# A change to a kernel

A Trainium2 kernel in Tile for eight cores. Each change is traced through the code before it is run; then its result is given, and at the end why.

## The inputs

From the reference program:

~~~python
kernel_name = 'mk_cond_seq_d1_seqx_r2_4a9d24'
~~~

The reference program's inputs, by name, type and shape, before any split over the cores:

~~~text
x: bfloat16 [2, 2048, 512]
cond_1024: bfloat16 [2, 512]
L0_cond_w_scale: bfloat16 [512, 512]
L0_cond_w_offset: bfloat16 [512, 512]
L0_cond_wq: bfloat16 [512, 512]
L0_cond_wk: bfloat16 [512, 512]
L0_cond_wv: bfloat16 [512, 512]
L0_cond_wo: bfloat16 [512, 512]
L0_cond_mlp_ln_scale: bfloat16 [512]
L0_cond_w1: bfloat16 [512, 2048]
L0_cond_w2: bfloat16 [2048, 512]
~~~

## The kernel

This version passes the check below. Parts that the changes do not touch are left out, as marked.

~~~python
import numpy as np
from concourse import mybir
import concourse.bass as bass
AF = mybir.ActivationFunctionType
OP = mybir.AluOpType
AX = mybir.AxisListType
f32 = mybir.dt.float32
bf16 = mybir.dt.bfloat16
f16 = mybir.dt.float16
L, D, NH, KD, MLP = 2048, 512, 16, 32, 2048
NT = L // 128
NCH = 4
SC = float(1.0 / np.sqrt(512.0))
SHIFT = 70.0
VS = 2.0 ** -10
EPS = 1e-5
GROUPS = [list(range(8))]
LAG = 3
PAIRS = {1, 3, 5, 7, 9, 11, 24, 37} | {32 * c + d for c in (1, 2) for d in (8, 15, 18, 21, 24, 27, 29, 31, 33)} | {96 + d for d in (8, 15, 19, 23, 27)}
LAST = ((0, 256), (256, 384), (384, 512))
LO, HI = 2.0 ** -112, 1e34
def input_shard_spec():
    return {}
def _rope_tables():
    inv = (10000.0 ** (-np.arange(0, KD, 2, dtype=np.float32) / KD)).astype(np.float32)
    ang = np.arange(L, dtype=np.float32)[:, None] * inv[None, :]
    c, s = np.cos(ang), np.sin(ang)
    cos = np.tile(np.repeat(c, 2, axis=1).T, (4, 1))
    sin = np.tile(np.stack([-s, s], axis=2).reshape(L, KD).T, (4, 1))
    tab = np.stack([cos, sin], axis=1).astype(np.float16)
    return np.ascontiguousarray(tab.reshape(128, 2, NCH, 512).transpose(2, 0, 1, 3))
def _exact_path(tc, ins, out, rope_dram, ident_dram, mask_dram):
    nc = tc.nc
# ... lines 34 to 39 left out
    ):
        ident = cp.tile([128, 128], f16, name="xident")
        nc.sync.dma_start(ident[:], ident_dram[:, :])
        identb = cp.tile([128, 128], bf16, name="xidentb")
        nc.vector.tensor_copy(identb[:], ident[:])
        mask = cp.tile([128, 4], f32, name="xmask")
        nc.sync.dma_start(mask[:], mask_dram[:, :])
        nhalf = cp.tile([128, 1], f32, name="xnhalf")
        nc.vector.memset(nhalf[:], -0.5)
        lnw = cp.tile([128, 4], bf16, name="xlnw")
        nc.sync.dma_start(lnw[:], ins["L0_cond_mlp_ln_scale"][:].rearrange("(k p) -> p k", p=128))
        hT = cp.tile([128, 4, L], f16, name="xhT")
        qk = [cp.tile([128, 4, L], f16, name=f"xqk{m}") for m in range(2)]
        Vx = cp.tile([128, NT, 512], bf16, name="xV")
        qm = cp.tile([128, L], f16, name="xqm")
        yall = hT[:].rearrange("p k l -> p (k l)").rearrange("p (t c) -> p t c", c=512)
        def stats(xin):
            st = wp.tile([128, 6], f32, name="xst", tag="xst")
            nc.vector.bn_stats(st[:], xin)
            mv = wp.tile([128, 2], f32, name="xmv", tag="xmv")
            nc.vector.bn_aggr(mv[:], st[:])
            ve = wp.tile([128, 1], f32, name="xve", tag="xve")
            nc.vector.tensor_scalar(ve[:], mv[:, 1:2], EPS, None, OP.add)
            rs = wp.tile([128, 1], f32, name="xrs", tag="xrs")
            nc.gpsimd.tensor_tensor(rs[:], ve[:], nhalf[:], OP.pow)
            return mv, rs
        def transposed(src, idt, dt, dst):
            tp = pp.tile([128, 4, 128], dt, name="xtp", tag="xb", bufs=2)
            for k in range(4):
                nc.tensor.transpose(tp[:, k, :], src[:, 128 * k:128 * k + 128], idt[:])
            nc.vector.tensor_copy(dst, tp[:])
        with tc.For_i(0, 2) as bb:
            xb = x[bass.ds(bb, 1), :, :].rearrange("o l d -> (o l) d")
            condT = wp.tile([128, 4], bf16, name="xcond", tag="xcond")
            nc.sync.dma_start(condT[:], cond[bass.ds(bb, 1), :].rearrange("o (k p) -> p (o k)", p=128))
            mods = []
            for nm in ("L0_cond_w_scale", "L0_cond_w_offset"):
                w = wp.tile([128, 4, 512], bf16, name="xwm", tag="xwm")
                nc.sync.dma_start(w[:], wv3(nm))
                ps = pp.tile([128, 512], f32, name="xps", tag="xa", bufs=2)
                cb_ = wp.tile([128, 4, 128], bf16, name="xcb", tag="xcb")
                nc.vector.tensor_copy(cb_[:], condT[:].unsqueeze(2).to_broadcast([128, 4, 128]))
                for k in range(4):
                    nc.tensor.matmul(ps[:], cb_[:, k, :], w[:, k, :], start=(k == 0), stop=(k == 3))
                md = wp.tile([128, 512], f32, name="xmd", tag=f"xmd{len(mods)}", bufs=1)
                nc.vector.tensor_copy(md[:], ps[:])
                mods.append(md)
            with tc.For_i(0, NT) as t:
                xt = wp.tile([128, 512], bf16, name="xxt", tag="xxt")
                nc.sync.dma_start(xt[:], xb[bass.ds(t * 128, 128), :])
                mv, rs = stats(xt[:])
                h = wp.tile([128, 512], f32, name="xh", tag="xh")
                nc.vector.tensor_scalar(h[:], xt[:], mv[:, 0:1], rs[:], OP.subtract, OP.mult)
                nc.vector.tensor_tensor(h[:], h[:], mods[0][:], OP.mult)
                h16 = wp.tile([128, 512], f16, name="xh16", tag="xh16")
                nc.vector.tensor_tensor(h16[:], h[:], mods[1][:], OP.add)
                transposed(h16, ident, f16, hT[:, :, bass.ds(t * 128, 128)])
            for m, nm in enumerate(("L0_cond_wq", "L0_cond_wk")):
                w = wp.tile([128, 4, 512], bf16, name="xwm", tag="xwm")
                nc.sync.dma_start(w[:], wv3(nm))
                wB = wp.tile([128, 4, 512], bf16, name="xwB", tag="xwB", bufs=1)
# ... lines 101 to 103 left out
                with tc.For_i(0, NCH) as j:
                    rp = wp.tile([128, 2, 512], f16, name="xrp", tag="xrp")
                    nc.sync.dma_start(rp[:], rope_dram[bass.ds(j, 1), :, :, :].rearrange("o p a f -> (o p) a f"))
                    for cb in range(4):
                        ts = []
                        for i, ww in enumerate((w, wB)):
                            ps = pp.tile([128, 512], f32, name="xps", tag="xa", bufs=2)
                            for k in range(4):
                                nc.tensor.matmul(ps[:], ww[:, k, 128 * cb:128 * cb + 128], hT[:, k, bass.ds(j * 512, 512)], start=(k == 0), stop=(k == 3))
                            tt = wp.tile([128, 512], f32, name="xtt", tag=f"xtt{i}")
                            nc.vector.tensor_tensor(tt[:], ps[:], rp[:, i, :], OP.mult)
                            ts.append(tt)
                        nc.vector.tensor_tensor(qk[m][:, cb, bass.ds(j * 512, 512)], ts[0][:], ts[1][:], OP.add)
            w = wp.tile([128, 4, 512], bf16, name="xwm", tag="xwm")
            nc.sync.dma_start(w[:], wv3("L0_cond_wv"))
            with tc.For_i(0, NT) as t:
                ps = pp.tile([128, 512], f32, name="xps", tag="xa", bufs=2)
                for k in range(4):
                    nc.tensor.matmul(ps[:], hT[:, k, bass.ds(t * 128, 128)], w[:, k, :], start=(k == 0), stop=(k == 3))
                nc.vector.tensor_copy(Vx[:, bass.ds(t, 1), :].rearrange("p o c -> p (o c)"), ps[:])
            with tc.For_i(0, 4) as cb:
                with tc.For_i(0, 4) as hh:
                    mk = wp.tile([128, 1], f32, name="xmk", tag="xmk")
                    nc.vector.tensor_copy(mk[:], mask[:, bass.ds(hh, 1)])
                    nc.vector.tensor_scalar(qm[:], qk[0][:, bass.ds(cb, 1), :].rearrange("p o l -> p (o l)"), mk[:], None, OP.mult)
                    with tc.For_i(0, NT) as qt:
                        S = pp.tile([128, L], f32, name="xS", tag="xS", bufs=1)
                        for j in range(4):
                            nc.tensor.matmul(S[:, 512 * j:512 * j + 512], qm[:, bass.ds(qt * 128, 128)],
                                             qk[1][:, bass.ds(cb, 1), 512 * j:512 * j + 512].rearrange("p o l -> p (o l)"), start=True, stop=True)
                        mx = wp.tile([128, 1], f32, name="xmx", tag="xmx")
                        nc.vector.reduce_max(mx[:], S[:], axis=AX.X)
                        nm_ = wp.tile([128, 1], f32, name="xnm", tag="xnm")
                        nc.vector.tensor_scalar(nm_[:], mx[:], -SC, None, OP.mult)
                        P = wp.tile([128, L], bf16, name="xP", tag="xP")
                        sm = wp.tile([128, 1], f32, name="xsm", tag="xsm")
                        nc.scalar.activation(P[:], S[:], AF.Exp, bias=nm_[:], scale=SC, accum_out=sm[:])
                        PT = wp.tile([128, 16, 128], bf16, name="xPT", tag="xPT")
                        for q4 in range(4):
                            transposed(P[:, 512 * q4:512 * q4 + 512], identb, bf16, PT[:, 4 * q4:4 * q4 + 4, :])
                        yp = pp.tile([128, 512], f32, name="xps", tag="xa", bufs=2)
                        for kt in range(NT):
                            nc.tensor.matmul(yp[:, 0:32], PT[:, kt, :], Vx[:, kt, bass.ds(cb * 128 + hh * 32, 32)], start=(kt == 0), stop=(kt == NT - 1))
                        rc = wp.tile([128, 1], f32, name="xrc", tag="xrc")
                        nc.vector.reciprocal(rc[:], sm[:])
                        nc.vector.tensor_scalar(yall[:, bass.ds(qt, 1), bass.ds(cb * 128 + hh * 32, 32)].rearrange("p o c -> p (o c)"),
                                                yp[:, 0:32], rc[:], None, OP.mult)
            wo = wp.tile([128, 4, 512], bf16, name="xwm", tag="xwm")
            nc.sync.dma_start(wo[:], wv3("L0_cond_wo"))
            w1 = cp.tile([128, 4, MLP], bf16, name="xw1")
            nc.sync.dma_start(w1[:], wv3("L0_cond_w1"))
            w2 = cp.tile([128, 16, 512], bf16, name="xw2")
            nc.sync.dma_start(w2[:], wv3("L0_cond_w2"))
            with tc.For_i(0, NT) as t:
                xt = wp.tile([128, 512], bf16, name="xxt", tag="xxt")
                nc.sync.dma_start(xt[:], xb[bass.ds(t * 128, 128), :])
                yT = wp.tile([128, 4, 128], f16, name="xyT", tag="xyT")
                transposed(yall[:, bass.ds(t, 1), :].rearrange("p o c -> p (o c)"), ident, f16, yT[:])
                ps = pp.tile([128, 512], f32, name="xps", tag="xa", bufs=2)
                for k in range(4):
                    nc.tensor.matmul(ps[:], yT[:, k, :], wo[:, k, :], start=(k == 0), stop=(k == 3))
                x1 = wp.tile([128, 512], f32, name="xx1", tag="xx1")
                nc.vector.tensor_tensor(x1[:], ps[:], xt[:], OP.add)
                mv, rs = stats(x1[:])
                h16 = wp.tile([128, 512], f16, name="xh16", tag="xh16")
                nc.vector.tensor_scalar(h16[:], x1[:], mv[:, 0:1], rs[:], OP.subtract, OP.mult)
                h2T = wp.tile([128, 4, 128], f16, name="xh2T", tag="xh2T")
                transposed(h16, ident, f16, h2T[:])
                nc.vector.tensor_tensor(h2T[:], h2T[:], lnw[:].unsqueeze(2).to_broadcast([128, 4, 128]), OP.mult)
                H = pp.tile([128, L], f32, name="xS", tag="xS", bufs=1)
                for m in range(16):
                    for k in range(4):
                        nc.tensor.matmul(H[:, 128 * m:128 * m + 128], w1[:, k, 128 * m:128 * m + 128], h2T[:, k, :], start=(k == 0), stop=(k == 3))
                G = wp.tile([128, 16, 128], f16, name="xG", tag="xG")
                nc.scalar.activation(G[:].rearrange("p a b -> p (a b)"), H[:], AF.Gelu_apprx_tanh)
                ps = pp.tile([128, 512], f32, name="xps", tag="xa", bufs=2)
                for m in range(16):
                    nc.tensor.matmul(ps[:], G[:, m, :], w2[:, m, :], start=(m == 0), stop=(m == 15))
                ot = wp.tile([128, 512], bf16, name="xot", tag="xot")
                nc.vector.tensor_tensor(ot[:], ps[:], x1[:], OP.add)
                nc.sync.dma_start(out[bass.ds(bb, 1), bass.ds(t * 128, 128), :].rearrange("o t d -> (o t) d"), ot[:])
def kernel(tc, ins, outs):
# ... lines 186 to 194 left out
    with tc.sbuf_pool(name="flagp", bufs=1) as fp:
        bad = fp.tile([1, 1], mybir.dt.int32, name="bad")
# ... lines 197 to 200 left out
def _fast_path(tc, ins, out, rope_dram, ident_dram, pid, b, g, bad):
# ... lines 202 to 207 left out
    ):
        ident = cp.tile([128, 128], f16, name="ident")
        condT = cp.tile([128, 4], bf16, name="condT")
        wsc = cp.tile([128, 4, 512], bf16, name="wsc")
        wof = cp.tile([128, 4, 512], bf16, name="wof")
        wraw = cp.tile([128, 4, 3, 128], bf16, name="wraw")
        wpB = cp.tile([128, 4, 2, 128], bf16, name="wpB")
        WA = cp.tile([128, 4, 2, 128], f16, name="WA")
        WP = [cp.tile([128, 4, 2, 128], f16, name=f"WP{h}") for h in range(2)]
        WV = cp.tile([128, 4, 128], f16, name="WV")
        xT0 = cp.tile([128, 8, 1, 4, 64], f16, name="xT0")
        xT13 = cp.tile([128, 3, 4, 8, 64], f16, name="xT13")
        xT = [[xT0[:, :, 0, k, :] for k in range(4)]] + [[xT13[:, j, k, :, :] for k in range(4)] for j in range(3)]
        rope = [cp.tile([128, 2, 512], f16, name=f"rope{j}") for j in range(4)]
        qT = [cp.tile([128, 2, 512], f16, name=f"qT{j}") for j in range(4)]
        kT = [cp.tile([128, 2, 512], f16, name=f"kT{j}") for j in range(4)]
        V = [[cp.tile([128, 4, 2, 33], bf16, name=f"V{j}{p}") for p in range(2)] for j in range(4)]
        wo = cp.tile([128, 4, 512], bf16, name="wo")
        w1 = cp.tile([128, 4, MLP], bf16, name="w1")
        w2 = cp.tile([128, 16, 512], bf16, name="w2")
        lnw = cp.tile([128, 4], bf16, name="lnw")
        xres0 = cp.tile([128, 512], bf16, name="xres0")
        xres13 = cp.tile([128, 3, 512], bf16, name="xres13")
        xres = [xres0[:]] + [xres13[:, j, :] for j in range(3)]
        nhalf = cp.tile([128, 4], f32, name="nhalf")
        sane = cp.tile([128, 8], f32, name="sane")
        ones = cp.tile([128, 1], f16, name="ones")
        mpad = [cp.tile([128, 2, 4, 128], f16, name=f"mpad{j}") for j in range(2)]
        mx = cp.tile([128, NCH, 2, 4, 2], f32, name="mx")
        xo = x[:, :, :].rearrange("b (c r t) d -> b c (r t) d", c=NCH, r=8)
        wr = lambda nm: ins[nm][:, bass.ds(g * 128, 128)].rearrange("(k p) c -> p k c", p=128)
        state = {}
        def open_exchange(*dsts):
            cm = tc.collective(replica_groups=GROUPS, shared_outs=list(dsts), sems=len(dsts))
            state["cm"] = [cm, cm.__enter__(), list(dsts), 0]
        def run_exchange(out_ap, in_ap, **kw):
            cm, cc, dsts, n = state["cm"]
            inc = cc.remote_dma_broadcast_einops(out_ap, in_ap, remote_sem=cc.sems[n], **kw)
            cc.wait_inc(cc.sems[n], inc, acquire=[dsts[n]])
            state["cm"][3] += 1
            if n == len(dsts) - 1:
                cm.__exit__(None, None, None)
        ET = mybir.EngineType
# ... lines 251 to 264 left out
        def loads_late():
            nc.sync.dma_start(rope[0][:], rope_dram[0])
            nc.sync.dma_start(wraw[:, :, 2, :], wr("L0_cond_wv"))
            for j in range(1, 4):
                nc.sync.dma_start(rope[j][:], rope_dram[j])
        w2v = ins["L0_cond_w2"][:, :].rearrange("(k p) c -> p k c", p=128)
        def load_wo():
            nc.sync.dma_start(lnw[:], ins["L0_cond_mlp_ln_scale"][:].rearrange("(k p) -> p k", p=128))
            nc.sync.dma_start(wo[:], ins["L0_cond_wo"][:, :].rearrange("(k p) c -> p k c", p=128))
        def load_w1(k):
            nc.sync.dma_start(w1[:, k, :], ins["L0_cond_w1"][128 * k:128 * k + 128, :])
        def load_w2(k):
            nc.sync.dma_start(w2[:, 4 * k:4 * k + 4, :], w2v[:, 4 * k:4 * k + 4, :])
# ... lines 278 to 284 left out
        warm = wp.tile([128, 128], f16, name="warm", tag="warm", bufs=1)
# ... lines 286 to 289 left out
        def swap_pairs(m):
            for h in range(2):
                nc.gpsimd.tensor_copy(wpB[:, :, m, :].rearrange("p k (i h) -> p k i h", h=2)[:, :, :, h],
                                      wraw[:, :, m, :].rearrange("p k (i h) -> p k i h", h=2)[:, :, :, 1 - h])
        def ln_stats(xin):
            st = wp.tile([128, 6], f32, name="st", tag="st", bufs=4)
            nc.vector.bn_stats(st[:], xin)
            mv = wp.tile([128, 2], f32, name="mv", tag="mv", bufs=4)
            nc.vector.bn_aggr(mv[:], st[:])
            ve = wp.tile([128, 1], f32, name="ve", tag="ve", bufs=4)
            nc.vector.tensor_scalar(ve[:], mv[:, 1:2], EPS, None, OP.add)
            rs = wp.tile([128, 1], f32, name="rs", tag="rs", bufs=4)
            nc.gpsimd.tensor_tensor(rs[:], ve[:], nhalf[:, 0:1], OP.pow)
            return mv, rs
        def ln_apply(xin, h2, mv, rs):
            nc.vector.tensor_scalar(h2, xin, mv[:, 0:1], rs[:], OP.subtract, OP.mult)
        def share_norm(c, mvrs):
            xh = wp.tile([128, 512], f16, name="xh", tag="xh", bufs=4)
            ln_apply(xres[c], xh[:], *mvrs)
            return xh
        def send_tile(n):
            return wp.tile([128, 4, 2, n, 4, 64], f16, name="send", tag=f"send{n}", bufs=1)
        def share_tr(xh, bb, tp):
            for k in range(4):
                nc.tensor.transpose(tp[:, k, :], xh[64 * bb:64 * bb + 64, 128 * k:128 * k + 128], ident[64 * bb:64 * bb + 64, 64 * bb:64 * bb + 64])
        def share_one(send, i, xh, bb, cpy):
            tp = pp.tile([128, 4, 64], f16, name="tp", tag="S", bufs=3)
            share_tr(xh, bb, tp)
            cpy(send[:, :, bb, i, :, :], tp[:].unsqueeze(1).to_broadcast([128, 4, 4, 64]))
        def share_both(send, i, xh, cpy):
            tp = pp.tile([128, 2, 4, 4, 64], f16, name="tp", tag="S", bufs=3)
            for bb in range(2):
                share_tr(xh, bb, tp[:, bb, 0, :, :])
            cpy(send[:, :, :, i, :, :].rearrange("p d b k t -> p b d (k t)"),
                tp[:, :, 0, :, :].rearrange("p b k t -> p b (k t)").unsqueeze(2).to_broadcast([128, 2, 4, 256]))
        def share_trigger(i, dst, send):
            if i == 0:
                return xcc.remote_dma_broadcast_einops(dst[:].rearrange("p r c k t -> p r (c k t)"), send[:].rearrange("p d b c k t -> p (d b) (c k t)"),
                                                       remote_sem=xcc.sems[i], rearrange="R p S f -> S p R f")
            return xcc.remote_dma_broadcast_einops(dst[:].rearrange("p c k r t -> p (c k) r t"), send[:].rearrange("p d b c k t -> p (d b) (c k) t"),
                                                   remote_sem=xcc.sems[i], rearrange="R p S q t -> S p q R t")
        def proj_mm(m, j, w, dst):
            for k in range(4):
                nc.tensor.matmul(dst, w[:, k, m, :], xT[j][k], start=(k == 0), stop=(k == 3))
        def rtiles():
            t1 = wp.tile([128, 512], f16, name="t1", tag="t1", bufs=3)
            t2 = wp.tile([128, 512], f16, name="t2", tag="t2", bufs=3)
            return t1, t2
        def rope_half(m, j, h, src, dst):
            nc.vector.scalar_tensor_tensor(dst[:], src, cc_[:, 2 * h + m:2 * h + m + 1], rope[j][:, h, :], OP.add, OP.mult)
        def pad_add(eng, dst, t1, t2, p):
            for jj in range(2):
                h = 2 * p + jj
                eng.tensor_tensor(dst[64 * jj:64 * jj + 32, p, :], t1[32 * h:32 * h + 32, :], t2[32 * h:32 * h + 32, :], OP.add)
        def pad_dma(eng, dst, t1, t2):
            r = wp.tile([128, 512], f16, name="rr", tag="rr", bufs=2)
            eng.tensor_tensor(r[:], t1[:], t2[:], OP.add)
            for h in range(4):
                nc.sync.dma_start(dst[64 * (h % 2):64 * (h % 2) + 32, h // 2, :], r[32 * h:32 * h + 32, :])
        def vproj(j, p, tag="m", bufs=1):
            vp = pp.tile([128, 4, 2, 32], f32, name="vp", tag=tag, bufs=bufs)
# ... lines 351 to 361 left out
        wps = pp.tile([128, 128], f32, name="wps", tag="m", bufs=1)
        def dummy(n):
            for i in range(n):
                nc.tensor.matmul(wps[:], warm[:], warm[:], start=True, stop=True)
# ... lines 366 to 380 left out
        mv3 = wp.tile([128, 3, 2], f32, name="mv3", tag="mv3", bufs=1)
        sts = []
        for j in range(1, 4):
            st = wp.tile([128, 6], f32, name="st", tag="st", bufs=4)
# ... lines 385 to 388 left out
        ve3 = wp.tile([128, 3], f32, name="ve3", tag="ve3", bufs=1)
        nc.vector.tensor_scalar(ve3[:], mv3[:, :, 1], EPS, None, OP.add)
        rs3 = wp.tile([128, 3], f32, name="rs3", tag="rs3", bufs=1)
        nc.gpsimd.tensor_tensor(rs3[:], ve3[:], nhalf[:, 0:3], OP.pow)
        dummy(34)
        modp = pp.tile([128, 8], f32, name="modp", tag="acc", bufs=1)
# ... lines 395 to 399 left out
        scl = cp.tile([128, 4], f32, name="scl")
        nc.vector.tensor_copy(scl[:], modp[:, 0:4])
        def scale_pairs(h, ks=range(4)):
            for k in ks:
                nc.vector.tensor_scalar(WP[h][:, k, :, :].rearrange("q p (m c) -> q m p c", m=2),
                                        (wraw[:, k, 0:2, :], wpB[:, k, :, :])[h].rearrange("q m (p c) -> q m p c", p=2), scl[:, k:k + 1], None, OP.mult)
        scale_pairs(0)
        xh = []
        for j in range(1, 4):
            t = wp.tile([128, 512], f16, name="xh", tag="xh", bufs=4)
            ln_apply(xres[j], t[:], mv3[:, j - 1, :], rs3[:, j - 1:j])
            xh.append(t)
        share_both(snd13, 0, xh[0], act_cp)
        modo = pp.tile([128, 8], f32, name="modo", tag="acc", bufs=1)
# ... lines 414 to 417 left out
        ofs = cp.tile([128, 4], f16, name="ofs")
        nc.vector.tensor_copy(ofs[:], modo[:, 0:4])
        scale_pairs(1, (0, 1))
        cps = pp.tile([128, 8], f32, name="cps", tag="acc", bufs=1)
# ... lines 422 to 424 left out
        cc_ = cp.tile([128, 8], f32, name="cc")
# ... lines 426 to 430 left out
        tp2 = pp.tile([128, 2, 4, 4, 64], f16, name="tp", tag="S", bufs=3)
        for bb in range(2):
            share_tr(xh[1], bb, tp2[:, bb, 0, :, :])
        dve_cp(snd13[:, :, :, 1, :, :].rearrange("p d b k t -> p b d (k t)"),
               tp2[:, :, 0, :, :].rearrange("p b k t -> p b (k t)").unsqueeze(2).to_broadcast([128, 2, 4, 256]))
        share_both(snd13, 2, xh[2], act_cp)
        inc13 = share_trigger(1, xT13, snd13)
        def scale_rest(ms, ks=range(4)):
            for m in ms:
                for k in ks:
                    nc.gpsimd.tensor_scalar(WV[:, k, :] if m == 2 else WA[:, k, m, :], wraw[:, k, m, :], scl[:, k:k + 1], None, OP.mult)
        scale_rest((2,), (0, 1))
        xcc.wait_inc(xcc.sems[0], inc0, acquire=[xT0[:]])
        dummy(6)
        def pair_mm(S, p, h):
            for k in range(4):
                nc.tensor.matmul(S, WP[h][:, k, p, :], xT[0][k], start=(k == 0), stop=(k == 3))
        def pair_pad(p, t1, t2):
            for m in range(2):
                for jj in range(2):
                    src_ = slice(64 * m + 32 * jj, 64 * m + 32 * jj + 32)
                    eng = nc.gpsimd if p == 0 and m == 0 and jj == 0 else nc.vector
                    eng.tensor_tensor((qT, kT)[m][0][64 * jj:64 * jj + 32, p, :], t1[src_, :], t2[src_, :], OP.add)
        SA = pp.tile([128, 512], f32, name="SA", tag="acc", bufs=1)
        SB = pp.tile([128, 2, 512], f32, name="S", tag="S", bufs=3)
        pair_mm(SA[:], 0, 0)
        pair_mm(SB[:, 0, :], 0, 1)
        t1, t2 = rtiles()
        nc.vector.scalar_tensor_tensor(t1[:], SA[:], cc_[:, 4:5], rope[0][:, 0, :], OP.add, OP.mult)
        nc.vector.scalar_tensor_tensor(t2[:], SB[:, 0, :], cc_[:, 5:6], rope[0][:, 1, :], OP.add, OP.mult)
        pair_pad(0, t1, t2)
        scale_rest((2,), (2, 3))
        scale_rest((1, 0))
        def submax(c, p, t):
            qs = slice(128 * t, 128 * t + 128)
            S = pp.tile([128, 2, 512], f32, name="S", tag="S", bufs=3)
            for h in range(2):
                nc.tensor.matmul(S[:, h, :], qT[c][64 * h:64 * h + 64, p, qs], kT[0][64 * h:64 * h + 64, p, :], start=True, stop=True)
            nc.vector.reduce_max(mx[:, c, p, t, :], S[:], axis=AX.X)
        def max_col(c, p):
            nc.vector.tensor_scalar(mpad[c % 2][:, p, :, 32::64], mx[:, c, p, :, :], -1.0, -SHIFT / SC, OP.mult, OP.add)
        def max_add(c, p, tag="m"):
            tq = pp.tile([128, 4, 128], f16, name="tq", tag=tag, bufs=3 if tag == "S" else 1)
            for t in range(4):
                nc.tensor.transpose(tq[:, t, :], mpad[c % 2][:, p, t, :], ident[:])
            nc.vector.tensor_tensor(qT[c][:, p, :], qT[c][:, p, :], tq[:].rearrange("p a b -> p (a b)"), OP.add)
        dummy(30)
        submax(0, 0, 0)
        submax(0, 0, 1)
        vp0 = vproj(0, 0, "acc", 1)
        nc.scalar.activation(V[0][0][:, :, :, 0:32], vp0[:], AF.Copy, scale=VS)
        submax(0, 0, 2)
        xcc.wait_inc(xcc.sems[1], inc13, acquire=[xT13[:]])
        xcm.__exit__(None, None, None)
        recv0 = wp.tile([128, 8, 64], f16, name="recv", tag="recv", bufs=2)
        state["recv", 0] = recv0
        open_exchange(recv0[:])
        def swap_dma(qa):
            qb = wp.tile([128, 512], f16, name="qb", tag="qb", bufs=2)
            for h in range(2):
                nc.sync.dma_start(qb[:].rearrange("(i h) f -> h i f", h=2)[h], qa[:].rearrange("(i h) f -> h i f", h=2)[1 - h])
            return qb
        A1 = pp.tile([128, 512], f32, name="A", tag="m", bufs=1)
        proj_mm(1, 1, WA, A1[:])
        k1a = wp.tile([128, 512], f16, name="qa", tag="qa", bufs=2)
# ... lines 496 to 498 left out
        p1 = [wp.tile([128, 512], f16, name="p1", tag=t, bufs=2) for t in ("ra", "rb")]
        p1t = rtiles()
        def pair1(h):
            S1 = pp.tile([128, 2, 512], f32, name="S", tag="S", bufs=3)
            pair_mm(S1[:, 0, :], 1, h)
            nc.scalar.activation(p1[h][:], S1[:, 0, :], AF.Identity, bias=cc_[:, 6 + h:7 + h])
            nc.gpsimd.tensor_tensor(p1t[h][:], p1[h][:], rope[0][:, h, :], OP.mult)
        pair1(0)
        max_col(0, 0)
        max_add(0, 0, "acc")
        def k_mm(j):
            A = pp.tile([128, 512], f32, name="A", tag="m", bufs=1)
            B = pp.tile([128, 512], f32, name="B", tag="m", bufs=1)
            proj_mm(1, j, WA, A[:])
            proj_mm(1, j, WB, B[:])
            ra, rb = rope_evac(1, A[:], B[:])
            t1, t2 = rtiles()
            nc.gpsimd.tensor_tensor(t1[:], ra[:], rope[j][:, 0, :], OP.mult)
            nc.gpsimd.tensor_tensor(t2[:], rb[:], rope[j][:, 1, :], OP.mult)
            pad_dma(nc.gpsimd, kT[j], t1, t2)
        def v_part(j, p):
            vp = vproj(j, p)
            nc.vector.tensor_scalar(V[j][p][:, :, :, 0:32], vp[:], VS, None, OP.mult)
        def q_half(c, h, m=0):
            if h == 0:
                state["qA", c] = pp.tile([128, 512], f32, name="A", tag="m", bufs=1)
            A = state["qA", c]
            for k in (2 * h, 2 * h + 1):
                nc.tensor.matmul(A[:], WA[:, k, m, :], xT[c][k], start=(k == 0), stop=(k == 3))
            if h == 0:
                return
            qa = wp.tile([128, 512], f16, name="qa", tag="qa", bufs=2)
            nc.vector.tensor_scalar(qa[:], A[:], cc_[:, m:m + 1], None, OP.add)
            state["qk"[m], c] = (qa, swap_dma(qa))
        def q_rope(c):
            qa, qb = state["q", c]
            t1, t2 = rtiles()
            nc.vector.tensor_tensor(t1[:], qa[:], rope[c][:, 0, :], OP.mult)
            nc.vector.tensor_tensor(t2[:], qb[:], rope[c][:, 1, :], OP.mult)
            pad_dma(nc.vector, qT[c], t1, t2)
        def k_rope(j):
            qa, qb = state["k", j]
            t1, t2 = rtiles()
            nc.vector.tensor_tensor(t1[:], qa[:], rope[j][:, 0, :], OP.mult)
            nc.vector.tensor_tensor(t2[:], qb[:], rope[j][:, 1, :], OP.mult)
            pad_add(nc.vector, kT[j], t1, t2, 0)
            pad_add(nc.gpsimd, kT[j], t1, t2, 1)
        steps = [(c, p, kt) for c in range(NCH) for p in range(2) for kt in range(NT)]
        hooks = [[] for _ in range(len(steps) + 1)]
        def at(i, fn, *a):
            hooks[i].append((fn, a))
        def pv(i):
            c, p, kt = steps[i]
            P = state.pop(("P", i))
            if kt == 0:
                state["acc"] = pp.tile([128, 4, 2, 33], f32, name="acc", tag="acc", bufs=1)
            acc = state["acc"]
            for qt in range(4):
                for h in range(2):
                    nc.tensor.matmul(acc[:, qt, h, :], P[:, h, 128 * qt:128 * qt + 128], V[kt // 4][p][:, kt % 4, h, :],
                                     start=(kt == 0 and qt == 0 and h == 0), stop=(kt == NT - 1), skip_group_check=True)
            if kt == NT - 1:
                finish_pair(c, p, acc)
        def finish_pair(c, p, acc):
            if p == 0:
                state["yb"] = wp.tile([128, 4, 128], f16, name="yb", tag="yb", bufs=2)
            yb = state["yb"]
            a0 = wp.tile([128, 8, 33], f32, name="a0", tag="a0", bufs=2)
            nc.vector.tensor_copy(a0[:], acc[:].rearrange("p a b c -> p (a b) c"))
            rc = wp.tile([128, 8], f32, name="rc", tag="rc", bufs=2)
            nc.vector.reciprocal(rc[:], a0[:, :, 32])
            nc.vector.tensor_tensor(yb[:, :, 64 * p:64 * p + 64].rearrange("p a (b c) -> p a b c", c=32),
                                    a0[:, :, 0:32].rearrange("p (a b) c -> p a b c", b=2),
                                    rc[:].rearrange("p (a b) -> p a b", b=2).unsqueeze(3).to_broadcast([128, 4, 2, 32]), OP.mult)
            nc.vector.scalar_tensor_tensor(sane[:], a0[:, :, 32], LO, sane[:], OP.is_ge, OP.mult)
            nc.vector.scalar_tensor_tensor(sane[:], a0[:, :, 32], HI, sane[:], OP.is_le, OP.mult)
        def exchange(c):
            yb = state["yb"]
            ty = pp.tile([128, 4, 128], f16, name="ty", tag="acc" if c == NCH - 1 else "m", bufs=1)
            for qt in range(4):
                nc.tensor.transpose(ty[:, qt, :], yb[:, qt, :], ident[:])
            ys = wp.tile([128, 8, 64], f16, name="ys", tag="ys", bufs=2)
            nc.vector.tensor_scalar(ys[:], ty[:].rearrange("p a (h b) -> p (a h) b", b=64), cv[:], None, OP.add)
            run_exchange(state["recv", c][:], ys[:], rearrange="R p S f -> S p R f")
            if c == 0:
                open_pair(0)
        def m_wo(c, gs=range(4)):
            recv = state["recv", c]
            if 0 in gs:
                state["xp", c] = pp.tile([128, 512], f32, name="xp", tag="m", bufs=1)
            xp = state["xp", c]
            for gg in gs:
                nc.tensor.matmul(xp[:], recv[:, 2 * gg:2 * gg + 2, :], wo[:, gg, :], start=(gg == 0), stop=(gg == 3))
            if 3 not in gs:
                return
            x1 = wp.tile([128, 512], f32, name="x1", tag="x1", bufs=2)
            nc.vector.tensor_tensor(x1[:], xp[:], xres[c], OP.add)
            state["x1", c] = x1
            state["ln", c] = ln_stats(x1[:])
        def m_ln(c):
            h2 = wp.tile([128, 512], f16, name="h2", tag="h2", bufs=2)
            ln_apply(state["x1", c][:], h2[:], *state["ln", c])
            state["h2", c] = h2
        def m_tr(c):
            h2 = state["h2", c]
            th = pp.tile([128, 4, 128], f16, name="th", tag="m", bufs=1)
            for k in range(4):
                nc.tensor.transpose(th[:, k, :], h2[:, 128 * k:128 * k + 128], ident[:])
            hT = wp.tile([128, 4, 128], f16, name="hT", tag="hT", bufs=2)
            nc.vector.tensor_tensor(hT[:], th[:], lnw[:].unsqueeze(2).to_broadcast([128, 4, 128]), OP.mult)
            state["hT", c] = hT
            state["G", c] = wp.tile([128, 16, 128], f16, name="G", tag="G", bufs=2)
        def m_w1(c, m4, ms, last=False):
            hT = state["hT", c]
            if 0 in ms:
                state["hp", c, m4] = pp.tile([128, 512], f32, name="hp", tag="S" if last else "m", bufs=3 if last else 1)
            hp = state["hp", c, m4]
            for mm in ms:
                m = 4 * m4 + mm
                for k in range(4):
                    nc.tensor.matmul(hp[:, 128 * mm:128 * mm + 128], w1[:, k, 128 * m:128 * m + 128], hT[:, k, :],
                                     start=(k == 0), stop=(k == 3))
            if 3 not in ms:
                return
            if last:
                nc.scalar.activation(state["G", c][:, 4 * m4:4 * m4 + 4, :].rearrange("p a b -> p (a b)"), hp[:], AF.Gelu_apprx_tanh)
                return
            hb = wp.tile([128, 512], f16, name="hb", tag="hb", bufs=3)
            nc.vector.tensor_copy(hb[:], hp[:])
            sq = wp.tile([128, 512], f16, name="sq", tag="sq", bufs=2)
            eng = nc.gpsimd
            eng.tensor_tensor(sq[:], hb[:], hb[:], OP.mult)
            eng.tensor_scalar(sq[:], sq[:], 0.044715, 1.0, OP.mult, OP.add)
            eng.tensor_tensor(sq[:], sq[:], hb[:], OP.mult)
            state["hb", c, m4] = (hb, sq)
        def m_gelu(c, m4, part=2):
            hb, sq = state["hb", c, m4]
            if part != 1:
                nc.scalar.activation(sq[:], sq[:], AF.Tanh, scale=float(np.sqrt(2.0 / np.pi)))
            if part == 0:
                return
            nc.vector.scalar_tensor_tensor(state["G", c][:, 4 * m4:4 * m4 + 4, :].rearrange("p a b -> p (a b)"), sq[:], 1.0, hb[:], OP.add, OP.mult)
        def m_w2(c, m8):
            if m8 == 0:
                state["op", c] = pp.tile([128, 512], f32, name="op", tag="m", bufs=1)
            op = state["op", c]
            for m in range(2 * m8, 2 * m8 + 2):
                nc.tensor.matmul(op[:], state["G", c][:, m, :], w2[:, m, :], start=(m == 0), stop=(m == 15))
        def m_out(c):
            ot = wp.tile([128, 512], bf16, name="ot", tag="ot", bufs=2)
            nc.vector.scalar_tensor_tensor(ot[:], state["op", c][:], 0.5, state["x1", c][:], OP.mult, OP.add)
            state["ot", c] = ot
        def m_gather(c):
            run_exchange(state["every", c][:], state["ot", c][:], repeat="R p f -> S p R f")
            open_pair(c + 1)
        def open_pair(c):
            if c < NCH - 1:
                state["every", c] = wp.tile([128, 8, 512], bf16, name="every", tag="every", bufs=2)
                state["recv", c + 1] = wp.tile([128, 8, 64], f16, name="recv", tag="recv", bufs=2)
                open_exchange(state["recv", c + 1][:], state["every", c][:])
            else:
                fl = wp.tile([128, 2, 8, 264], bf16, name="every", tag="every", bufs=2)
                state["halves"] = fl
                state["every", c] = [fl[:, lo // 256, :, lo % 256:lo % 256 + hi - lo + 8 * (lo == 0)] for lo, hi in LAST]
                open_exchange(*state["every", c])
        def m_store(c):
            every = state["every", c]
            for bb in range(2):
                nc.sync.dma_start(out[bb, 512 * c:512 * c + 512, :].rearrange("(r t) d -> t r d", r=8), every[64 * bb:64 * bb + 64, :, :])
        def check_rows():
            low = wp.tile([128, 1], f32, name="low", tag="low", bufs=1)
            nc.vector.tensor_reduce(low[:], state["halves"][:, 0, :, 256:264], AX.XY, OP.min)
            off = wp.tile([128, 1], f16, name="off", tag="off", bufs=1)
            nc.vector.tensor_scalar(off[:], low[:], -1.0, 1.0, OP.mult, OP.add)
            fps = pp.tile([1, 8], f32, name="fps", tag="acc", bufs=1)
            nc.tensor.matmul(fps[:, 0:1], off[:], ones[:], start=True, stop=True)
            nc.vector.tensor_copy(bad[:], fps[:, 0:1])
        def m_last(c):
            for i, (lo, hi) in enumerate(LAST):
                cs = slice(lo, hi)
                op = pp.tile([128, hi - lo], f32, name="opl", tag="S", bufs=3)
                for m in range(16):
                    nc.tensor.matmul(op[:], state["G", c][:, m, :], w2[:, m, cs], start=(m == 0), stop=(m == 15))
                ot = wp.tile([128, hi - lo + 8 * (lo == 0)], bf16, name="otl", tag=f"otl{i}", bufs=1)
                if lo == 0:
                    nc.vector.tensor_copy(ot[:, 256:264], sane[:])
                nc.vector.tensor_tensor(ot[:, 0:hi - lo], op[:], state["x1", c][:, cs], OP.add)
                every = state["every", c][i]
                run_exchange(every, ot[:], repeat="R p f -> S p R f")
# ... lines 688 to 692 left out
                                                       state["halves"][64 * bb:64 * bb + 64, h, :, 0:256])
        def tail_wo(c):
            recv = state["recv", c]
            for gg in range(4):
                nc.tensor.matmul(xpl[:], recv[:, 2 * gg:2 * gg + 2, :], wo[:, gg, :], start=False, stop=(gg == 3), skip_group_check=True)
            state["ln", c] = ln_stats(xpl[:])
            x1 = wp.tile([128, 512], f32, name="x1", tag="x1", bufs=2)
            nc.scalar.copy(x1[:], xpl[:])
            state["x1", c] = x1
            h2 = wp.tile([128, 512], f16, name="h2", tag="h2", bufs=2)
            ln_apply(x1[:], h2[:], *state["ln", c])
            state["h2", c] = h2
        def tail_tr(c):
            h2 = state["h2", c]
            hT = wp.tile([128, 4, 128], f16, name="hT", tag="hT", bufs=2)
            ths = [pp.tile([128, 2, 128], f16, name="thl", tag=t, bufs=n) for t, n in (("acc", 1), ("S", 3))]
            for k in range(4):
                nc.tensor.transpose(ths[k // 2][:, k % 2, :], h2[:, 128 * k:128 * k + 128], ident[:])
            nc.vector.tensor_tensor(hT[:, 0:2, :], ths[0][:], lnw[:, 0:2].unsqueeze(2).to_broadcast([128, 2, 128]), OP.mult)
            for k in (2, 3):
                nc.scalar.activation(hT[:, k, :], ths[1][:, k - 2, :], AF.Copy, scale=lnf[:, k:k + 1])
            state["hT", c] = hT
            state["G", c] = wp.tile([128, 16, 128], f16, name="G", tag="G", bufs=2)
        def vbias():
            cvp = pp.tile([128, 8], f32, name="cvp", tag="m", bufs=1)
            for k in range(4):
                nc.tensor.matmul(cvp[:, 0:1], wraw[:, k, 2, :], ofs[:, k:k + 1], start=(k == 0), stop=(k == 3))
            nc.vector.tensor_copy(cv[:], cvp[:, 0:1])
        def pad1():
            pair_pad(1, *p1t)
        cv = cp.tile([128, 1], f32, name="cv")
        lnf = cp.tile([128, 4], f32, name="lnf")
        order.__exit__(None, None, None)
        order = tc.manual_schedule(engines={ET.PE, ET.Activation, ET.DVE, ET.SP})
        order.__enter__()
# ... lines 728 to 743 left out
        at(16, vbias)
        at(60, lambda: nc.vector.tensor_copy(lnf[:], lnw[:]))
        at(26, load_wo)
        for k in range(4):
            at(28 + 3 * k, load_w1, k)
            at(44 + 3 * k, load_w2, k)
        subs = [((0, 1), (5, 7, 9, 11), 11, 14), ((1, 0), (20, 22, 24, 26), 26, 28)]
        for c in range(1, NCH):
            o = 32 * c
            ts = (o, o + 1, o + 5, o + 7) if c == 1 else (o + 3, o + 5, o + 6, o + 7)
            subs.append(((c, 1), ts, ts[3], o + 11))
            if c < NCH - 1:
                subs.append(((c + 1, 0), (o + 13, o + 17, o + 20, o + 23), o + 23, o + 26))
        for c, o, r in ((1, 9, 16), (2, 24, 28), (3, 37, 46)):
            at(o, q_half, c, 0)
            at(o + 1, q_half, c, 1)
            at(r, q_rope, c)
        for (c, p), ts, tc_, ta in subs:
            for t in range(4):
                at(ts[t], submax, c, p, t)
            at(tc_, max_col, c, p)
            at(ta, max_add, c, p, "S" if ta % 32 == 26 else "m")
        for c in range(1, NCH):
            o = 32 * c
# ... lines 768 to 771 left out
            at(o + 13, m_tr, c - 1)
            w = 4 if c == NCH - 1 else 3
            for m4 in range(4):
                at(o + 15 + w * m4, m_w1, c - 1, m4, (0, 1))
                at(o + 16 + w * m4, m_w1, c - 1, m4, (2, 3))
                at(o + min(21 + w * m4, 31), m_gelu, c - 1, m4, 0 if c == NCH - 1 and m4 == 3 else 2)
        for c in range(1, NCH):
            o = 32 * c
            last = c == NCH - 1
            if last:
                at(o + 29, m_w2, c - 1, 0)
# ... lines 783 to 790 left out
        def qk(i):
            c, p, kt = steps[i]
            S = pp.tile([128, 2, 512], f32, name="S", tag="S", bufs=3)
            for h in range(2):
                nc.tensor.matmul(S[:, h, :], kT[kt // 4][64 * h:64 * h + 64, p, 128 * (kt % 4):128 * (kt % 4) + 128],
                                 qT[c][64 * h:64 * h + 64, p, :], start=True, stop=True)
            P = wp.tile([128, 2, 512], bf16, name="P", tag="P", bufs=5)
            nc.scalar.activation(P[:], S[:], AF.Exp, scale=SC)
            state["P", i] = P
        def pv_due(i):
            j = i - LAG
            if j < 0 or (j % NT == 0 and j > 0):
                return []
            return [j - 1, j] if j % NT == 1 and j > NT else [j]
        i = 0
        while i < len(steps):
            group = (i, i + 1) if i in PAIRS else (i,)
            for n in group:
                qk(n)
            side = [h for n in group for h in hooks[n]]
            rows = (submax, max_col) if len(group) == 2 else ()
            for n in group:
                for j in pv_due(n):
# ... lines 814 to 821 left out
        for i in range(len(steps) - LAG, len(steps)):
            pv(i)
        wtail = pp.tile([128, 512], f32, name="wtail", tag="S", bufs=3)
        xpl = pp.tile([128, 512], f32, name="xpl", tag="S", bufs=3)
        def warm_pe(n):
            for i in range(n):
                nc.tensor.matmul(wtail[:], warm[:], w2[:, 0, :], start=True, stop=True)
        c = NCH - 1
        nc.tensor.matmul(xpl[:], ident[:], xres[c], start=True, stop=False, skip_group_check=True)
        junk = wp.tile([128, 1], f32, name="junk", tag="junk", bufs=1)
        nc.scalar.activation(junk[:], scl[:, 0:1], AF.Gelu_apprx_tanh)
        m_w2(c - 1, 2)
        m_w2(c - 1, 3)
        exchange(c)
        m_gelu(c - 1, 3, 1)
        for m8 in range(4, 8):
            m_w2(c - 1, m8)
        m_out(c - 1)
# ... lines 840 to 843 left out
        tail_tr(c)
        for m4 in range(4):
            m_w1(c, m4, (0, 1, 2, 3), last=True)
        m_last(c)
        check_rows()
        order.__exit__(None, None, None)
~~~

## The check

Each version is built for the chip and then run in the instruction-level simulator with its race detector on. The run must end, and the outputs must be finite and agree with the reference within bounds. A version can fail by a data race, a semaphore race, a deadlock, NaN or inf, wrong values, a read of memory that it has not written, or a refusal by the build. The simulator fills memory that was never written with NaN and refuses most reads of bytes that still belong to an earlier tile. Tile gives a tile its slot at its first write; tiles of one tag take their slots in the order in which the code first writes them, while other ready work may be reordered; a deadlock over slots is found when the kernel is built.

## Change 1, to the kernel above

~~~diff
--- before.py
+++ after.py
@@ -16,7 +16,7 @@
 EPS = 1e-5
 GROUPS = [list(range(8))]
 LAG = 3
-PAIRS = {1, 3, 5, 7, 9, 11, 24, 37} | {32 * c + d for c in (1, 2) for d in (8, 15, 18, 21, 24, 27, 29, 31, 33)} | {96 + d for d in (8, 15, 19, 23, 27)}
+PAIRS = {1, 3, 5, 7, 9, 11, 37} | {32 * c + d for c in (1, 2) for d in (8, 15, 18, 21, 24, 27, 29, 31, 33)} | {96 + d for d in (8, 15, 19, 23, 27)}
 LAST = ((0, 256), (256, 384), (384, 512))
 LO, HI = 2.0 ** -112, 1e34
 def input_shard_spec():
@@ -563,8 +563,11 @@
             if p == 0:
                 state["yb"] = wp.tile([128, 4, 128], f16, name="yb", tag="yb", bufs=2)
             yb = state["yb"]
-            a0 = wp.tile([128, 8, 33], f32, name="a0", tag="a0", bufs=2)
-            nc.vector.tensor_copy(a0[:], acc[:].rearrange("p a b c -> p (a b) c"))
+            if (c, p) == (NCH - 1, 1):
+                a0 = acc[:].rearrange("p a b c -> p (a b) c")
+            else:
+                a0 = wp.tile([128, 8, 33], f32, name="a0", tag="a0", bufs=2)
+                nc.vector.tensor_copy(a0[:], acc[:].rearrange("p a b c -> p (a b) c"))
             rc = wp.tile([128, 8], f32, name="rc", tag="rc", bufs=2)
             nc.vector.reciprocal(rc[:], a0[:, :, 32])
             nc.vector.tensor_tensor(yb[:, :, 64 * p:64 * p + 64].rearrange("p a (b c) -> p a b c", c=32),
@@ -574,7 +577,7 @@
             nc.vector.scalar_tensor_tensor(sane[:], a0[:, :, 32], HI, sane[:], OP.is_le, OP.mult)
         def exchange(c):
             yb = state["yb"]
-            ty = pp.tile([128, 4, 128], f16, name="ty", tag="acc" if c == NCH - 1 else "m", bufs=1)
+            ty = pp.tile([128, 4, 128], f16, name="ty", tag="S" if c == NCH - 1 else "m", bufs=3 if c == NCH - 1 else 1)
             for qt in range(4):
                 nc.tensor.transpose(ty[:, qt, :], yb[:, qt, :], ident[:])
             ys = wp.tile([128, 8, 64], f16, name="ys", tag="ys", bufs=2)
@@ -606,7 +609,7 @@
                 nc.tensor.transpose(th[:, k, :], h2[:, 128 * k:128 * k + 128], ident[:])
             hT = wp.tile([128, 4, 128], f16, name="hT", tag="hT", bufs=2)
             nc.vector.tensor_tensor(hT[:], th[:], lnw[:].unsqueeze(2).to_broadcast([128, 4, 128]), OP.mult)
-            state["hT", c] = hT
+            state["hT", c] = [hT[:, k, :] for k in range(4)]
             state["G", c] = wp.tile([128, 16, 128], f16, name="G", tag="G", bufs=2)
         def m_w1(c, m4, ms, last=False):
             hT = state["hT", c]
@@ -616,7 +619,7 @@
             for mm in ms:
                 m = 4 * m4 + mm
                 for k in range(4):
-                    nc.tensor.matmul(hp[:, 128 * mm:128 * mm + 128], w1[:, k, 128 * m:128 * m + 128], hT[:, k, :],
+                    nc.tensor.matmul(hp[:, 128 * mm:128 * mm + 128], w1[:, k, 128 * m:128 * m + 128], hT[k],
                                      start=(k == 0), stop=(k == 3))
             if 3 not in ms:
                 return
@@ -693,25 +696,36 @@
                                                        state["halves"][64 * bb:64 * bb + 64, h, :, 0:256])
         def tail_wo(c):
             recv = state["recv", c]
-            for gg in range(4):
-                nc.tensor.matmul(xpl[:], recv[:, 2 * gg:2 * gg + 2, :], wo[:, gg, :], start=False, stop=(gg == 3), skip_group_check=True)
-            state["ln", c] = ln_stats(xpl[:])
+            st = wp.tile([128, 2, 6], f32, name="st2", tag="st2", bufs=1)
+            for h in range(2):
+                hs = slice(256 * h, 256 * h + 256)
+                for gg in range(4):
+                    nc.tensor.matmul(xpl[h][:], recv[:, 2 * gg:2 * gg + 2, :], wo[:, gg, hs], start=False, stop=(gg == 3), skip_group_check=True)
+                nc.vector.bn_stats(st[:, h, :], xpl[h][:])
+            mv = wp.tile([128, 2], f32, name="mv", tag="mv", bufs=4)
+            nc.vector.bn_aggr(mv[:], st[:].rearrange("p a b -> p (a b)"))
+            ve = wp.tile([128, 1], f32, name="ve", tag="ve", bufs=4)
+            nc.vector.tensor_scalar(ve[:], mv[:, 1:2], EPS, None, OP.add)
+            rs = wp.tile([128, 1], f32, name="rs", tag="rs", bufs=4)
+            nc.gpsimd.tensor_tensor(rs[:], ve[:], nhalf[:, 0:1], OP.pow)
             x1 = wp.tile([128, 512], f32, name="x1", tag="x1", bufs=2)
-            nc.scalar.copy(x1[:], xpl[:])
+            h2 = [wp.tile([128, 256], f16, name="h2l", tag=f"h2l{h}", bufs=1) for h in range(2)]
+            for h in range(2):
+                nc.scalar.copy(x1[:, 256 * h:256 * h + 256], xpl[h][:])
+            for h in range(2):
+                ln_apply(x1[:, 256 * h:256 * h + 256], h2[h][:], mv, rs)
             state["x1", c] = x1
-            h2 = wp.tile([128, 512], f16, name="h2", tag="h2", bufs=2)
-            ln_apply(x1[:], h2[:], *state["ln", c])
             state["h2", c] = h2
         def tail_tr(c):
             h2 = state["h2", c]
-            hT = wp.tile([128, 4, 128], f16, name="hT", tag="hT", bufs=2)
+            hT = [wp.tile([128, 2, 128], f16, name="hTl", tag=f"hTl{h}", bufs=1) for h in range(2)]
             ths = [pp.tile([128, 2, 128], f16, name="thl", tag=t, bufs=n) for t, n in (("acc", 1), ("S", 3))]
             for k in range(4):
-                nc.tensor.transpose(ths[k // 2][:, k % 2, :], h2[:, 128 * k:128 * k + 128], ident[:])
-            nc.vector.tensor_tensor(hT[:, 0:2, :], ths[0][:], lnw[:, 0:2].unsqueeze(2).to_broadcast([128, 2, 128]), OP.mult)
-            for k in (2, 3):
-                nc.scalar.activation(hT[:, k, :], ths[1][:, k - 2, :], AF.Copy, scale=lnf[:, k:k + 1])
-            state["hT", c] = hT
+                nc.tensor.transpose(ths[k // 2][:, k % 2, :], h2[k // 2][:, 128 * (k % 2):128 * (k % 2) + 128], ident[:])
+            for k in (0, 1):
+                nc.scalar.activation(hT[0][:, k, :], ths[0][:, k, :], AF.Copy, scale=lnf[:, k:k + 1])
+            nc.vector.tensor_tensor(hT[1][:], ths[1][:], lnw[:, 2:4].unsqueeze(2).to_broadcast([128, 2, 128]), OP.mult)
+            state["hT", c] = [hT[k // 2][:, k % 2, :] for k in range(4)]
             state["G", c] = wp.tile([128, 16, 128], f16, name="G", tag="G", bufs=2)
         def vbias():
             cvp = pp.tile([128, 8], f32, name="cvp", tag="m", bufs=1)
@@ -747,14 +761,14 @@
         for k in range(4):
             at(28 + 3 * k, load_w1, k)
             at(44 + 3 * k, load_w2, k)
-        subs = [((0, 1), (5, 7, 9, 11), 11, 14), ((1, 0), (20, 22, 24, 26), 26, 28)]
+        subs = [((0, 1), (3, 5, 7, 9), 9, 13), ((1, 0), (20, 22, 24, 26), 26, 28)]
         for c in range(1, NCH):
             o = 32 * c
             ts = (o, o + 1, o + 5, o + 7) if c == 1 else (o + 3, o + 5, o + 6, o + 7)
             subs.append(((c, 1), ts, ts[3], o + 11))
             if c < NCH - 1:
                 subs.append(((c + 1, 0), (o + 13, o + 17, o + 20, o + 23), o + 23, o + 26))
-        for c, o, r in ((1, 9, 16), (2, 24, 28), (3, 37, 46)):
+        for c, o, r in ((1, 9, 16), (2, 29, 34), (3, 37, 46)):
             at(o, q_half, c, 0)
             at(o + 1, q_half, c, 1)
             at(r, q_rope, c)
@@ -774,7 +788,8 @@
             for m4 in range(4):
                 at(o + 15 + w * m4, m_w1, c - 1, m4, (0, 1))
                 at(o + 16 + w * m4, m_w1, c - 1, m4, (2, 3))
-                at(o + min(21 + w * m4, 31), m_gelu, c - 1, m4, 0 if c == NCH - 1 and m4 == 3 else 2)
+                late = c == NCH - 1 and m4 >= 2
+                at(31 + o if late else o + 21 + w * m4 if 21 + w * m4 < 31 else o + 31, m_gelu, c - 1, m4, 0 if late else 2)
         for c in range(1, NCH):
             o = 32 * c
             last = c == NCH - 1
@@ -822,17 +837,20 @@
         for i in range(len(steps) - LAG, len(steps)):
             pv(i)
         wtail = pp.tile([128, 512], f32, name="wtail", tag="S", bufs=3)
-        xpl = pp.tile([128, 512], f32, name="xpl", tag="S", bufs=3)
+        xplt = pp.tile([128, 2, 512], f32, name="xpl", tag="S", bufs=3)
+        xpl = [xplt[:, h, 0:256] for h in range(2)]
         def warm_pe(n):
             for i in range(n):
                 nc.tensor.matmul(wtail[:], warm[:], w2[:, 0, :], start=True, stop=True)
         c = NCH - 1
-        nc.tensor.matmul(xpl[:], ident[:], xres[c], start=True, stop=False, skip_group_check=True)
+        for h in range(2):
+            nc.tensor.matmul(xpl[h][:], ident[:], xres[c][:, 256 * h:256 * h + 256], start=True, stop=False, skip_group_check=True)
         junk = wp.tile([128, 1], f32, name="junk", tag="junk", bufs=1)
         nc.scalar.activation(junk[:], scl[:, 0:1], AF.Gelu_apprx_tanh)
         m_w2(c - 1, 2)
         m_w2(c - 1, 3)
         exchange(c)
+        m_gelu(c - 1, 2, 1)
         m_gelu(c - 1, 3, 1)
         for m8 in range(4, 8):
             m_w2(c - 1, m8)
~~~

### Trace

1. The hunks, in order.
- `PAIRS` loses 24.
- `finish_pair`: for (3,1), `a0` is a view of PSUM `acc`.
- `exchange`: `ty` of c=3 moves from tag "acc" to tag "S".
- `m_tr`, `m_w1`: `hT` becomes a list of four views.
- `tail_wo`: two 256-column halves, new `st2`, `h2l0/1`.
- `tail_tr`: `hTl0/1`; ScalarE and VectorE swap halves.
- `subs` and `q_half` steps move: (0,1) earlier, q of c=2 from 24/25/28 to 29/30/34.
- `m_gelu`: c=3, m4=2 moves to step 127 with part 0.
- Tail: `xplt` [128,2,512] f32 in tag "S"; added `m_gelu(c - 1, 2, 1)`.

2. `PAIRS`. Old run: 24 pairs with 25, then 26. New run: 24 and 25 single, then 26. `qk` visits every step once in both cases. The hook dispatch in lines 814 to 821 is left out.

3. `finish_pair` for (3,1). Is any VectorE op given two PSUM tensor inputs? The Trainium skill, PSUM — Partial Sum Buffer, states that a second PSUM tensor input reads as zeros. `reciprocal` has one input, `a0`. The `tensor_tensor` has `a0` (PSUM) and `rc` (SBUF). The `scalar_tensor_tensor` ops have `a0` and `sane` (SBUF). All reads are f32 and come from VectorE alone, after the last `pv` matmul. The view [128,8,33] equals the old tile's shape.

4. Tag "S" (3 slots) in the tail. First writes in code order as printed: `xplt`, then `ty` in `exchange(3)`. `wtail` is written only by `warm_pe`, whose calls are left out. `xplt` is held until `tail_wo`. `ty` is freed by the `ys` op. Can the three wait on each other? `wtail`, `xplt` and `ty` make three tiles for three slots, and the earlier `S` tiles are freed by their Exp activations. Later `ths[1]`, `hp` and `opl` come after `tail_wo` has finished with `xplt`. Size: `xplt` is 2×512×4 = 4096 bytes, two banks, equal to the `S` tile of `qk`, so the tag does not grow. `ths[0]` in "acc" waits only for the reads of step 3.

5. `tail_wo` accumulation. `xpl[0]` is bytes 0–1023 of the first bank and `xpl[1]` bytes 2048–3071, the second bank. Does the second `start=True` clear the bits of the first half? A first matmul clears only its own bank, and the stride of 512 f32 puts the halves in separate banks. Each half therefore holds `xres` plus four added products. `bn_stats` writes `st[:, 0, :]` and `st[:, 1, :]`, both before `bn_aggr` reads 12 values. The Trainium skill does not say how `bn_aggr` treats two groups; the groups are equal at 256 elements each. ScalarE and VectorE read the same bank of one tile, which Tile serializes. `x1` is fully written by the two copies.

6. `tail_tr`. k=0,1 read `h2[0]` columns 0–127, 128–255; k=2,3 read `h2[1]`. `lnf[:, 0:2]` is covered by `tensor_copy(lnf[:], lnw[:])` at step 60. `hT[k]` maps to feature block k, matching `w1[:, k, ...]`. The `m_tr` list gives the old views unchanged.

7. Moved hooks for c=0. `submax(0,1,·)` at 3,5,7,9 reads `qT[0][:, 1]`, which `pad1` writes; its hook is in the left-out lines 728 to 743, so its step cannot be set against 3. `max_col` 9 and `max_add` 13 keep their order, before `qk(16)` uses p=1. `q_half(1)` at 9, 10 frees its "m" tile at 10, before `max_add` at 13.

8. q of c=2. `q_half` at 29 writes `A` (tag "m", one slot), and 30 finishes and reads it. `max_add(1,0)` is at 28 (28 % 32 ≠ 26, tag "m"), before it, and no printed "m" tile lies between 29 and 30. `q_rope(2)` at 34 precedes `submax(2,0,·)` at 45. Tag "qa" (2 slots): q2 written 30, read 34; q3 written 38, read 46. No cycle appears there.

9. GELU timing for c=3: o=96, w=4, data chunk 2.
- `m_w1` halves: m4=0 at 111/112, m4=1 at 115/116, m4=2 at 119/120, m4=3 at 123/124. The second half writes `hb` (3 slots) and `sq` (2 slots).
- Old `m_gelu`: 117, 121, 125 (part 2), 127 (part 0 for m4=3).
- New: 117, 121 (part 2), then 127 part 0 for both m4=2 and m4=3.
- `sq`: sq0 written 112, freed 117; sq1 116, freed 121; sq2 120 takes the slot of sq0; sq3 124 takes the slot of sq1. sq2 and sq3 live to the tail, two tiles in two slots.
- `hb`: hb3 at 124 needs hb0, freed at 117. Three slots suffice.
- c=1,2 (w=3): 21, 24, 27, 30 are all below 31, so the steps are unchanged.

10. Who reads `G` before the late writes? `m_w2(c, m8)` reads `G[:, 2*m8:2*m8+2]`. `m_w2(2,0)` at 125 reads rows 0–1 (m4=0). In the tail, m8=2,3 read rows 4–7 (m4=1, written at 121). m8=4,5 read rows 8–11 (m4=2), and m8=6,7 read rows 12–15. The order is `exchange(c)`, `m_gelu(2,2,1)`, `m_gelu(2,3,1)`, then `range(4, 8)`, so rows 8–15 are written before they are read. Tanh is applied once per `sq`: part 0 returns after it and part 1 skips it. m8=1 sits in left-out lines and reads rows 2–3, already written at 117.

11. In-order queues under `manual_schedule`. VectorE tail: the (3,1) finish, `ys`, two GELU ops, `m_out`. `ys` waits for TensorE's `ty` transposes, which wait for `yb` (earlier on VectorE) and a free "S" slot. On TensorE the `xplt` seeds and `m_w2` 2,3 precede them and need only `xres`, an "S" slot and `G` rows 4–7. `op` holds tag "m" from 125 to `m_out`, and nothing new asks for "m" in that window. The GELU ops wait for Tanh at 127 on ScalarE, which waits for GpSimd products of 120 and 124. No wait points backward.

12. Space. New SBUF per partition: `st2` 48, `h2l` 2×512, `hTl` 2×512, about 2.1 KiB. The total cannot be formed from the printed lines. PSUM stays at 6 + 1 + 1 banks.

13. Weighing. No printed line yields a certain fault. The riskiest new access is the seeded accumulation in two halves, closed by `xplt[:, h, 0:256]` on a [128, 2, 512] tile, which gives each half its own bank. Next is the late read of `G` rows 8–11, closed by `m_gelu(c - 1, 2, 1)` ahead of `range(4, 8)`. Open points are the step of `pad1` against `submax` at 3, any "m" or "qa" tile in left-out hooks near 29–34, and the SBUF total. On the printed lines the version is expected to pass.

Verdict before the run: it passes the check (chance of passing: 66 in 100).

### Result

The version passed the check.

## Why change 1 passed

A near version deadlocked:

~~~text
concourse.bass_interp.DeadlockException: Deadlock detected!
Tile tq_1247 (needed by I-1248, InstMatmult from kernel.py::475) is waiting for a slot of tag 'm' of pool 'psum' (bufs=1); all of that tag's slots are held by A_1244.
If the tiles on a line above must be live at the same time, raise bufs= for their tag or give some of them another tag.
Core 0, ins I-1249, InstMatmult from kernel.py::475 deadlocked waiting for instruction I-1248, InstMatmult from kernel.py::475 to start in instruction I-1249
Core 0, ins I-1250, InstMatmult from kernel.py::475 deadlocked waiting for instruction I-1248, InstMatmult from kernel.py::475 to start in instruction I-1250
[cut]
~~~

From that version to this one (the hunks that bear on the fault; 9 others are left out):

~~~diff
--- before.py
+++ after.py
@@ -17,5 +17,5 @@
 GROUPS = [list(range(8))]
 LAG = 3
-PAIRS = {1, 3, 5, 7, 9, 11, 28, 37} | {32 * c + d for c in (1, 2) for d in (8, 15, 18, 21, 24, 27, 29, 31, 33)} | {96 + d for d in (8, 15, 19, 23, 27)}
+PAIRS = {1, 3, 5, 7, 9, 11, 37} | {32 * c + d for c in (1, 2) for d in (8, 15, 18, 21, 24, 27, 29, 31, 33)} | {96 + d for d in (8, 15, 19, 23, 27)}
 LAST = ((0, 256), (256, 384), (384, 512))
 LO, HI = 2.0 ** -112, 1e34
@@ -755,5 +769,5 @@
             if c < NCH - 1:
                 subs.append(((c + 1, 0), (o + 13, o + 17, o + 20, o + 23), o + 23, o + 26))
-        for c, o, r in ((1, 9, 16), (2, 28, 34), (3, 37, 46)):
+        for c, o, r in ((1, 9, 16), (2, 29, 34), (3, 37, 46)):
             at(o, q_half, c, 0)
             at(o + 1, q_half, c, 1)
~~~

The weak place is PSUM tag "m", which has one slot (`bufs=1`). `q_half` writes `A` in two calls: h=0 allocates it, issues k=0,1 and returns; only h=1 issues k=2,3 and the `tensor_scalar` that reads `A` and frees the slot. Any other "m" tile first written between the two calls cannot get a slot.

The near version had `(2, 28, 34)`. `max_add` of (1,0) is also at 28, with tag "m" since `28 % 32` is not 26. The `q_half` loop registers its hooks before the `subs` loop, so `A` was written first and `tq` next. The message names the pair: `tq_1247` waits for tag 'm', held by `A_1244`. The matmuls of h=1, at 29, stand behind the transposes I-1248 to I-1250 on TensorE, whose order `manual_schedule` keeps. Having 28 in `PAIRS` did not bring them ahead.

This version has `(2, 29, 34)`: `tq` is written and read at 28, and `A` lives from 29 to 30. The original kernel was protected by `(2, 24, 28)`, with `A` freed at 25.

The rule comes from the code and the message: where `manual_schedule` keeps TensorE's order, a one-slot tile held across hooks must see no other first write of its tag on TensorE ahead of its own remaining matmuls. The pass settles nothing about the chip.

The trace in hindsight. Step 8 decided it: `A` takes the "m" slot at 29, is read at 30, and `max_add(1,0)` at 28 comes before. It did not note that one step earlier the registration order puts `A` ahead of `tq`. Step 7 (`pad1` against `submax` at 3), step 4 (`warm_pe` calls), step 2 (hook dispatch) and step 10 (`m_w2` with m8=1) rested on left-out lines; step 5 rested on a guess about `bn_aggr` over two groups. The pass settles these for the simulator, along with unseen "m" or "qa" tiles near 29–34 and the SBUF total. Step 13 ranked the split accumulation as riskiest; the near run points to the "m" slot.

To carry over. When a hook that holds a one-slot PSUM tile across two steps is moved, list every first write of that tag from its first step to its last, including hooks on the same step in their registration order.
